# A change to a kernel

A Trainium2 kernel in raw Bass. Each change is traced through the code before it is run; then its result is given, and at the end why.

## The inputs

From the reference program:

~~~python
kernel_name = 'mk_decoder_postln_d1_seqx_r8_68d850'
~~~

The reference program's inputs, by name, type and shape:

~~~text
x: float32 [64, 64, 128]
ctx_768: float32 [64, 64, 96]
L0_attn_g1: float32 [128]
L0_attn_Wq: float32 [1024, 128]
L0_attn_Wkv: float32 [128, 128]
L0_attn_Wout: float32 [128, 1024]
L0_attn_g2: float32 [128]
L0_xattn_Wq: float32 [128, 1024]
L0_xattn_Wk: float32 [96, 1024]
L0_xattn_Wv: float32 [96, 1024]
L0_xattn_Wo: float32 [1024, 128]
L0_xattn_bo: float32 [128]
L0_ffn_Wr: float32 [8, 128]
L0_ffn_br: float32 [8]
L0_ffn_Wl1: float32 [8, 128, 512]
L0_ffn_bl1: float32 [8, 512]
L0_ffn_Wl2: float32 [8, 256, 128]
L0_ffn_bl2: float32 [8, 128]
L0_ffn_biases_N: float32 [8]
~~~

## The kernel

This version passes the check below. Parts that the changes do not touch are left out, as marked.

~~~python
from contextlib import ExitStack
import concourse.bass as bass
from concourse import mybir
F32 = mybir.dt.float32
F32R = mybir.dt.float32r
BF16 = mybir.dt.bfloat16
U32 = mybir.dt.uint32
ALU = mybir.AluOpType
ACT = mybir.ActivationFunctionType
AX = mybir.AxisListType
P = 128
D = 128
SEQ = 64
PB = P // SEQ
HEADS = 16
DH = 64
NBLK = HEADS * DH // P
HBLK = NBLK // 2
EPS = 1e-5
FUTURE = -32768.0
def later(t, n):
    return t >= n if isinstance(t, int) else True
def decoder(nc, x, ctxT, g1, wqT, wkvT, woutT, g2, xwq, xwk, xwvT, xwo, bo, wrT, br, wl1, bl1, wl2, bl2, bN, out, xbuf, zbuf):
    TOK = x.shape[0]
    T = TOK // P
    CD = ctxT.shape[0]
    NE = wrT.shape[1]
    HID = wl2.shape[2] * P
    NH = HID // P
    GT = 4
    G = T // GT
    GN = GT * P
    W = NBLK * P
    HW = W // 2
    CAP = TOK
    K2 = 2
    G_A = G - 2
    J_A = (K2 * G_A * GN - NE * (P - 1)) // P
    J = K2 * TOK // P + NE - 1
    JB = 4
    NOWHERE = 1 << 30
    ROW = D + 2
    XB = 12
    EB = 8
    YB = 8
    NVO = HEADS * D // HW
    HVO = HEADS // NVO
    ctx = ExitStack()
    with ctx:
        def sb(name, shape, dt=F32):
            return ctx.enter_context(nc.sbuf_tensor(name, shape, dt))
        def sem(name):
            return ctx.enter_context(nc.semaphore(name))
        bank = [ctx.enter_context(nc.psum_tensor(f"bank{i}", [P, 512], F32)) for i in range(8)]
        ident = sb("ident", [P, P])
        ident_b = sb("ident_b", [P, P], BF16)
        causal = sb("causal", [P, HEADS // 2, SEQ], BF16)
# ... lines 58 to 63 left out
        bo_sb = sb("bo_sb", [P, D])
        br_sb = sb("br_sb", [P, NE])
        bN_sb = sb("bN_sb", [P, NE])
        stage = sb("stage", [P, 512])
        wq_hi, wq_lo = sb("wq_hi", [P, W], F32R), sb("wq_lo", [P, W], F32R)
        wkv_sb = sb("wkv_sb", [P, 2 * DH])
        arena = sb("arena", [P, 4 * W + DH])
        wout_sb = arena[:, 0:W].rearrange("p (a d) -> p a d", a=NBLK)
        qn = arena[:, W:2 * W]
        OT = arena[:, 2 * W:3 * W].rearrange("p (a q) -> p a q", a=NBLK)
        wide = arena[:, 3 * W:4 * W + DH]
        xwq_hi, xwk_hi = sb("xwq_hi", [P, W], F32R), sb("xwk_hi", [CD, W], F32R)
        xwq_lo, xwk_lo = sb("xwq_lo", [P, W], F32R), sb("xwk_lo", [CD, W], F32R)
# ... lines 77 to 88 left out
        X = sb("X", [P, T, D])
        st = sb("st", [P, 6])
        mv = sb("mv", [P, 2, 2])
        ve = sb("ve", [P, 2, 1])
        rs = sb("rs", [P, 2, 1])
        xn = sb("xn", [P, 2, D])
        xs = sb("xs", [P, 2, D])
        yS = sb("yS", [P, D])
        yg = sb("yg", [P, D])
        vS = sb("vS", [P, 2, DH])
        xT = sb("xT", [P, 2, P])
        xT_hi, xT_lo = sb("xT_hi", [P, 2, P], F32R), sb("xT_lo", [P, 2, P], F32R)
        ssq = sb("ssq", [P, HEADS + 1])
        rq = sb("rq", [P, HEADS + 1])
        rinv = sb("rinv", [P, HEADS + 1])
        kn = sb("kn", [P, PB, DH])
        QT = sb("QT", [P, 2, NBLK, P])
        kT = sb("kT", [P, 2, P])
        KT = sb("KT", [P, 2, NBLK, P])
        VBD = sb("VBD", [P, 2, PB, NBLK, P])
        PR = sb("PR", [P, 2, W])
        PT = sb("PT", [P, W])
        L = sb("L", [P, HEADS])
# ... lines 112 to 141 left out
        before = sb("before", [P, G + 1, NE], BF16)
# ... lines 143 to 182 left out
        frs = sb("frs", [P, G, GT])
        fnb = sb("fnb", [P, G, GT])
        block = ctx.enter_context(nc.Block())
        x_first, x_rest = sem("x_first"), sem("x_rest")
        w_in, w_out, w_vo, w_cross, w_ffn = sem("w_in"), sem("w_out"), sem("w_vo"), sem("w_cross"), sem("w_ffn")
        staged, split, consts = sem("staged"), sem("split"), sem("consts")
        zeroed, w_ids = sem("zeroed"), sem("w_ids")
        slices = []
        for c in range(2):
            slices.append((wqT[:, c * HW:(c + 1) * HW], P, wq_hi[:, c * HW:(c + 1) * HW], wq_lo[:, c * HW:(c + 1) * HW]))
        for src, rows, hi, lo in ((xwq, P, xwq_hi, xwq_lo), (xwk, CD, xwk_hi, xwk_lo)):
            for c in range(2):
                cs = slice(c * HW, (c + 1) * HW)
                slices.append((src[:, cs], rows, hi[:, cs], lo[:, cs]))
        SELF_SPLITS, CROSS_SPLITS, ALL_SPLITS = 2, 6, len(slices)
        def staging(n):
            return PT[:, n * HW:(n + 1) * HW] if n < SELF_SPLITS else stage[0:slices[n][1], :]
        a = {n: sem("a_" + n) for n in (
            "stats", "rstd", "xn", "xT_ps", "xT", "xhi", "xlo", "kv", "q", "sq", "vS", "v0", "v1", "ssq", "pow",
            "cap", "qn", "kn", "knT", "kT", "qT_ps", "qT", "s", "exp", "sum", "norm", "pT_ps", "pT",
            "o", "oT", "y", "yS", "y1", "yrstd", "yn", "yr", "z1", "zrstd", "x1")}
        b = {n: sem("b_" + n) for n in (
            "vo", "vo_hi", "vo_lo", "ctx", "chi", "clo", "xs", "xT_ps", "xhi", "xlo", "q", "qT",
            "k", "kT0", "kT1", "kT2", "kT3", "u", "u0", "u1", "u2", "u3", "s", "max", "sub", "exp", "norm", "sum",
            "pT_ps", "pT", "y", "r", "rb", "z1", "zrstd", "x2")}
        f = {n: sem("f_" + n) for n in (
            "ids", "xg", "T_ps", "T", "sc_ps", "sc", "scored", "sh", "ex", "top", "picks", "picked", "before", "pos", "where",
# ... lines 210 to 215 left out
        SUM_BANK = (1, 4, 5, 0, 2, 3, 6, 7)
        def pipeline(eng, body, first, last):
            for i in range(first):
                body(i, i % 2)
            with eng.Fori(first // 2, T // 2 - 1) as j:
                body(2 * j, 0)
                body(2 * j + 1, 1)
            for i in range(T - 2, last + 1):
                body(i, i % 2)
        A_FIRST = 8
        CROSS_END = T + 3
        CONSTS = 18
        TABLE_A, TABLE_B = 15, 15
        def T_bank(g):
            return 1 if g == G - 1 else 4
        def score_bank(g):
            return 1 if g == G - 1 else 4
        def place_bank(g):
            return 1 if g == G - 1 else 4
        LATE_SENDS = {2: 2, 4: 4, 6: 5, 8: 6, 10: 7}
        LAST_SENDS = {16: 0, 19: 1, 22: 2, 24: 3, 27: 4, 30: 5, 32: 6, 34: 7}
        def T_at(g):
            return GT * g + 6
        def scores_at(g):
            return GT * g + 7
        def places_at(g):
            return GT * g + 8
        def due(i, at):
            return next((g for g in range(G - 1) if at(g) == i), None)
# ... lines 245 to 258 left out
        def sent_all(eng, groups):
            for n in range(2):
                eng.wait_ge(f[f"sent{n}"], 16 * GT * K2 * ((groups + 1 - n) // 2))
        def put_wait(eng, t):
            eng.wait_ge(hs[f"put{t % YB}"], 16 * (t // YB + 1))
# ... lines 264 to 270 left out
        def expert_numbers(eng_type, t, known):
            numbers(eng_type, e_tab, NE - 1, t, known)
        def of_tile(fn, i, q, back):
            t = i - back
            if isinstance(t, int) and not 0 <= t < J:
                return
            fn(t, (q - back) % JB)
# ... lines 278 to 282 left out
        CHUNK_BANK = (7, 2, 3, 0)
        S_BANK = (5, 6)
        def x_bank(t):
            return 0 if later(t, 2) else 1
        def first_x_bank(t):
            return 7 if later(t, 2) else 0
# ... lines 289 to 304 left out
        def has(t):
            return 0 <= t < T if isinstance(t, int) else True
        def stage_of(fn, i, p, back):
            t = i - back
            if isinstance(t, int) and not 0 <= t < T:
                return
            fn(t, (p - back) % 2)
        @block.sync
        def _(sp):
            x_v = x.rearrange("(t p) d -> p t d", p=P)
            sp.dma_start(X[:, 0:4, :], x_v[:, 0:4, :]).then_inc(x_first, 16)
            small = ((g1_sb[:, :], g1.rearrange("(p a) -> p a", a=1)), (wkv_sb[:, :], wkvT))
            for dst, src in small:
                sp.dma_start(dst, src).then_inc(w_in, 16)
            for n, (src, rows, _, _) in enumerate(slices):
                if n >= SELF_SPLITS:
                    sp.wait_ge(split, 2 * n)
                sp.dma_start(staging(n), src).then_inc(staged, 16)
                if n == 1:
                    sp.dma_start(wout_sb[:, :, :], woutT).then_inc(w_out, 16)
                    sp.dma_start(g2_sb[:, :], g2.partition_broadcast(P)).then_inc(w_out, 16)
                    sp.dma_start(X[:, 4:T, :], x_v[:, 4:T, :]).then_inc(x_rest, 16)
            sp.wait_ge(consts, CONSTS)
            sp.dma_start(xbuf.rearrange("(p a) d -> p a d", p=P),
                         blank[:, :].bitcast(F32).unsqueeze(1).broadcast_to([P, xbuf.shape[0] // P, ROW])).then_inc(w_ids, 16)
            sp.dma_start(b1_sb[:, :, :], bl1).then_inc(hs["b1"], 16)
            expert, first_row = {}, {}
            def load_rows(t, q):
                if t == J_A:
                    sent_all(sp, G)
                    sp.wait_ge(f["tableB"], TABLE_B)
                if t % EB == 0:
                    numbers(mybir.EngineType.SP, row_tab, xbuf.shape[0] - P, t, first_row)
                    expert_numbers(mybir.EngineType.SP, t, expert)
                if later(t, JB):
                    sp.wait_ge(hs["T1"], t - JB + 1)
                if later(t, XB):
                    put_wait(sp, t - XB)
                sp.dma_start(xin[:, t % XB, :], xbuf[bass.ds(first_row[t], P), :]).then_inc(hs[f"x{q}"], 16)
            def load_weights(t, q):
                if later(t, JB):
                    sp.wait_ge(hs["L1"], t - JB + 1)
                sp.dma_start(w_now[:, q, :], wl1[:, bass.ds(expert[t], 1), :].rearrange("d n h -> d (n h)"))\
                  .then_inc(hs[f"w{q}"], 16)
            def slot_tile(i, q):
                of_tile(load_rows, i, q, -4)
                of_tile(load_weights, i, q, -3)
            sent_all(sp, G_A)
            sp.wait_ge(f["tableA"], TABLE_A)
            sp.wait_ge(b["s"], 2 * (T - 1))
            for i in range(-4, J + 4):
                slot_tile(i, i % JB)
            z_v = zbuf.rearrange("(p t k) d -> p t k d", p=P, k=K2)
            out_v = out.rearrange("(t p) d -> p t d", p=P)
            for t in range(J - YB, J):
                put_wait(sp, t)
            for g in range(G):
                sp.dma_start(z_group[g], z_v[:, g * GT:(g + 1) * GT, :, :]).then_inc(o[f"z{g}"], 16)
            for g in range(G):
                sp.wait_ge(o["yo"], g + 1)
                sp.dma_start(out_v[:, g * GT:(g + 1) * GT, :], X[:, g * GT:(g + 1) * GT, :]).then_inc(o["out"], 16)
            sp.wait_ge(o["out"], 16 * G)
        @block.gpsimd
        def _(pool):
            def ln_in(t, p):
                pool.wait_ge(a["stats"], 3 * t + 3)
                nc.gpsimd.tensor_tensor(rs[:, p, :], ve[:, p, :], mhalf[:, 0:1], ALU.pow).then_inc(a["rstd"], 1)
# ... lines 372 to 423 left out
                nc.gpsimd.tensor_tensor(rq[:, :], ssq[:, :], mhalf[:, 0:HEADS + 1], ALU.pow).then_inc(a["pow"], 1)
# ... lines 425 to 429 left out
            def y_rstd(t, p):
                pool.wait_ge(a["y1"], 3 * t + 3)
                nc.gpsimd.tensor_tensor(rs2[:, :], ve2[:, :], mhalf[:, 0:1], ALU.pow).then_inc(a["yrstd"], 1)
            def z_rstd(t, p):
                pool.wait_ge(a["z1"], 3 * t + 3)
                nc.gpsimd.tensor_tensor(rs3[:, :], ve3[:, :], mhalf[:, 0:1], ALU.pow).then_inc(a["zrstd"], 1)
# ... lines 436 to 441 left out
            def body(i, p):
                if isinstance(i, int) and i == T - 1:
                    fetch(0, 0)
                    fetch(1, 1)
                stage_of(norms, i, p, 0)
                stage_of(z_rstd, i, p, 4)
                stage_of(ln_in, i, p, -2)
                stage_of(y_rstd, i, p, 3)
                stage_of(weights, i, p, 1)
# ... lines 451 to 456 left out
            def cross_tail(t, p):
                pool.wait_ge(b["z1"], 3 * t + 3)
                nc.gpsimd.tensor_tensor(rs3[:, :], ve3[:, :], mhalf[:, 0:1], ALU.pow).then_inc(b["zrstd"], 1)
# ... lines 460 to 521 left out
                nc.gpsimd.tensor_tensor(frs[:, g, :], fve[:, g, :], mhalf[:, 0:GT], ALU.pow).then_inc(o["rstd"], 1)
        @block.scalar
        def _(act):
            def x_T(t, p):
                act.wait_ge(a["xT_ps"], t + 1)
                if later(t, 2):
                    act.wait_ge(a["q"], 2 * (t - 1))
                    act.wait_ge(a["xlo"], t - 1)
                nc.scalar.activation(xT[:, p, :], bank[first_x_bank(t)][:, 0:P], ACT.Copy, scale=g1_sb[:, 0:1])\
                  .then_inc(a["xT"], 1)
                act.wait_ge(a["xT"], t + 1)
                nc.scalar.activation(xT_hi[:, p, :], xT[:, p, :], ACT.Copy).then_inc(a["xhi"], 1)
            def vo_round(c):
                act.wait_ge(b["vo"], c + 1)
                nc.scalar.activation(vo_hi[:, c, :], bank[4 + c][0:CD, :], ACT.Copy).then_inc(b["vo_hi"], 1)
            def squares(t, p):
                if later(t, 1):
                    act.wait_ge(a["ssq"], t)
                for c in range(2):
                    act.wait_ge(a["q"], 2 * t + c + 1)
                    nc.scalar.activation(wide[:, c * HW:(c + 1) * HW], bank[2 + c][:, :], ACT.Square)\
                      .then_inc(a["sq"], 1)
                act.wait_ge(a["kv"], t + 1)
                nc.scalar.activation(wide[:, W:W + DH], bank[1][:, 0:DH], ACT.Square).then_inc(a["sq"], 1)
                if later(t, 2):
                    act.wait_ge(a["v0"], t - 1)
                    act.wait_ge(a["v1"], t - 1)
                nc.scalar.activation(vS[:, p, :], bank[1][:, DH:2 * DH], ACT.Copy).then_inc(a["vS"], 1)
            def q_T(t, p):
                if later(t, 2):
                    act.wait_ge(a["s"], 2 * (t - 1))
                for c in range(2):
                    act.wait_ge(a["qT_ps"], 2 * t + c + 1)
                    nc.scalar.activation(QT[:, p, c * HBLK:(c + 1) * HBLK, :].rearrange("d a q -> d (a q)"),
                                         bank[4 + c][:, :], ACT.Copy).then_inc(a["qT"], 1)
                act.wait_ge(a["knT"], t + 1)
                nc.scalar.activation(kT[:, p, :], bank[6][:, 0:P], ACT.Copy).then_inc(a["kT"], 1)
            def k_norm(t, p):
                act.wait_ge(a["cap"], t + 1)
                if later(t, 1):
                    act.wait_ge(a["knT"], t)
                nc.scalar.activation(kn[:, :, :], bank[1][:, 0:DH].unsqueeze(1).broadcast_to([P, PB, DH]), ACT.Copy,
                                     scale=rinv[:, HEADS:HEADS + 1]).then_inc(a["kn"], 1)
            def v_bd(t, p):
                act.wait_ge(a["vS"], t + 1)
                if later(t, 2):
                    act.wait_ge(a["o"], 2 * (t - 1))
                for h in range(2):
                    v = nc.scalar.copy(VBD[h * DH:(h + 1) * DH, p, 1, 0, h * DH:(h + 1) * DH], vS[SEQ:2 * SEQ, p, :])
                v.then_inc(a["v1"], 1)
            def exp_half(t, p, c):
                if later(t, 2):
                    act.wait_ge(a["pT_ps"], 2 * (t - 1))
                act.wait_ge(a["s"], 2 * t + c + 1)
                nc.scalar.activation(PR[:, p, c * HW:(c + 1) * HW], bank[6 + c][:, :], ACT.Exp, scale=16.0)\
                  .then_inc(a["exp"], 1)
            def p_T(t, p, c):
                if later(t, 1):
                    act.wait_ge(a["o"], 2 * t)
                v = PT[:, :].rearrange("k (s a q) -> k s a q", s=PB, a=NBLK)
                act.wait_ge(a["pT_ps"], 2 * t + c + 1)
                nc.scalar.activation(v[:, :, c * HBLK:(c + 1) * HBLK, :],
                                     bank[4 + c][:, :].rearrange("k (a s q) -> k s a q", a=HBLK, s=PB),
                                     ACT.Copy).then_inc(a["pT"], 1)
            def o_T(t, p, s):
                if later(t, 1):
                    act.wait_ge(a["y"], t)
                act.wait_ge(a["o"], 2 * t + s + 1)
                nc.scalar.activation(OT[:, :, s * SEQ:(s + 1) * SEQ],
                                     bank[4 + s][:, :].rearrange("d (a q) -> d a q", a=NBLK), ACT.Copy)\
                  .then_inc(a["oT"], 1)
            def y_evac(t, p):
                act.wait_ge(a["y"], t + 1)
                if later(t, 1):
                    act.wait_ge(a["yn"], t)
                nc.scalar.activation(yS[:, :], bank[0][:, 0:D], ACT.Copy).then_inc(a["yS"], 1)
            act.dma_start(xwvT_sb[:, :, :], xwvT).then_inc(w_vo, 16)
            act.dma_start(xwo_sb[:, :, :], xwo).then_inc(w_vo, 16)
            act.dma_start(cT[:, :, :], ctxT[:, 0:2 * P].rearrange("c (a t) -> c a t", a=2)).then_inc(b["ctx"], 16)
            act.wait_ge(w_in, 32)
            act.wait_ge(zeroed, 1)
            def body(i, p):
                if isinstance(i, int) and i == 0:
                    x_T(0, 0)
                stage_of(squares, i, p, 0)
                stage_of(q_T, i, p, 1)
                stage_of(x_T, i, p, -1)
                stage_of(y_evac, i, p, 3)
                stage_of(lambda t, q: p_T(t, q, 0), i, p, 2)
                stage_of(lambda t, q: p_T(t, q, 1), i, p, 2)
                stage_of(lambda t, q: exp_half(t, q, 0), i, p, 1)
                stage_of(lambda t, q: exp_half(t, q, 1), i, p, 1)
                stage_of(k_norm, i, p, 0)
                stage_of(lambda t, q: o_T(t, q, 0), i, p, 2)
                stage_of(lambda t, q: o_T(t, q, 1), i, p, 2)
                stage_of(v_bd, i, p, 1)
                if isinstance(i, int) and i == 0:
                    for c in range(NVO):
                        vo_round(c)
            pipeline(act, body, A_FIRST, T - 1)
            def x_hi(t, p):
                act.wait_ge(b["xT_ps"], t - p + 2)
                if later(t, 2):
                    act.wait_ge(b["q"], 2 * (t - p))
                nc.scalar.activation(xT_hi[:, p, :], bank[x_bank(t)][:, p * P:(p + 1) * P], ACT.Copy)\
                  .then_inc(b["xhi"], 1)
            def c_hi(t, p):
                act.wait_ge(b["ctx"], 8 * (t - p) + 16)
                if later(t, 2):
                    act.wait_ge(b["u"], NVO * (t - 1))
                nc.scalar.activation(cT_hi[:, p, :], cT[:, p, :], ACT.Copy).then_inc(b["chi"], 1)
            def load_ctx(t):
                act.wait_ge(b["ctx"], 8 * t)
# ... lines 635 to 644 left out
            def b_exp(t, p, c):
                act.wait_ge(b["sub"], 2 * t + c + 1)
                v = PR[:, p, c * HW:(c + 1) * HW]
                nc.scalar.activation(v, v, ACT.Exp, scale=DH ** -0.5).then_inc(b["exp"], 1)
# ... lines 649 to 750 left out
                    m = nc.scalar.activation(X[:, g * GT + tt, :], bank[SUM_BANK[g]][:, tt * D:(tt + 1) * D], ACT.Identity,
                                             bias=fnb[:, g, tt:tt + 1], scale=frs[:, g, tt:tt + 1])
                m.then_inc(o["yo"], 1)
        @block.vector
        def _(dve):
            V = nc.vector
            V.memset(VBD[:, :, :, 0, :], 0.0).then_inc(zeroed, 1)
            def split_slice(n):
                _, rows, hi, lo = slices[n]
                dve.wait_ge(staged, 16 * max(n + 1, SELF_SPLITS))
                V.tensor_copy(hi, staging(n)).then_inc(split, 1)
                dve.wait_ge(split, 2 * n + 1)
                V.tensor_tensor(lo, staging(n), hi.bitcast(F32), ALU.subtract).then_inc(split, 1)
            def vo_split(c):
                dve.wait_ge(b["vo_hi"], c + 1)
                V.tensor_tensor(vo_lo[:, c, :], bank[4 + c][0:CD, :], vo_hi[:, c, :].bitcast(F32), ALU.subtract)\
                 .then_inc(b["vo_lo"], 1)
            def ln_stats(t, p):
                V.bn_stats(st[:, :], X[:, bass.ds(t, 1), :].rearrange("q a d -> q (a d)")).then_inc(a["stats"], 1)
            def ln_wait(t, p):
                dve.wait_ge(a["stats"], 3 * t + 1)
            def ln_var(t, p):
                V.bn_aggr(mv[:, p, :], st[:, :]).then_inc(a["stats"], 1)
                dve.wait_ge(a["stats"], 3 * t + 2)
                V.tensor_scalar(ve[:, p, :], mv[:, p, 1:2], EPS, None, ALU.add).then_inc(a["stats"], 1)
            def ln_a(t, p):
                ln_stats(t, p)
                ln_wait(t, p)
                ln_var(t, p)
# ... lines 780 to 785 left out
            def x_lo(t, p):
                dve.wait_ge(a["xhi"], t + 1)
                V.tensor_tensor(xT_lo[:, p, :], xT[:, p, :], xT_hi[:, p, :].bitcast(F32), ALU.subtract)\
                  .then_inc(a["xlo"], 1)
            def sums(t, p):
# ... lines 791 to 793 left out
                V.tensor_reduce(ssq[:, :], wide[:, :].rearrange("q (h d) -> q h d", d=DH), AX.X, ALU.add)\
                 .then_inc(a["ssq"], 1)
            def normalise(t, p):
                dve.wait_ge(a["pow"], t + 1)
                if later(t, 1):
                    dve.wait_ge(a["kn"], t)
                V.tensor_tensor(rinv[:, :], rq[:, :], caps[:, :], ALU.min).then_inc(a["cap"], 1)
                dve.wait_ge(a["cap"], t + 1)
                for c in range(2):
                    if later(t, 1):
                        dve.wait_ge(a["qT_ps"], 2 * t)
                    hs = slice(c * HEADS // 2, (c + 1) * HEADS // 2)
                    V.tensor_tensor(qn[:, c * HW:(c + 1) * HW].rearrange("q (h d) -> q h d", d=DH),
                                    bank[2 + c][:, :].rearrange("q (h d) -> q h d", d=DH),
                                    rinv[:, hs].unsqueeze(2).broadcast_to([P, HEADS // 2, DH]), ALU.mult)\
                     .then_inc(a["qn"], 1)
            def v_bd(t, p):
                dve.wait_ge(a["vS"], t + 1)
                if later(t, 2):
                    dve.wait_ge(a["o"], 2 * (t - 1))
                for h in range(2):
                    v = V.tensor_copy(VBD[h * DH:(h + 1) * DH, p, 0, 0, h * DH:(h + 1) * DH], vS[0:SEQ, p, :])
                v.then_inc(a["v0"], 1)
            def softmax(t, p):
                dve.wait_ge(a["exp"], 2 * (t + 1))
                v = PR[:, p, :].rearrange("q (h k) -> q h k", k=SEQ)
                V.tensor_reduce(L[:, :], v, AX.X, ALU.add).then_inc(a["sum"], 1)
                dve.wait_ge(a["sum"], 2 * t + 1)
                V.reciprocal(rL[:, p, :], L[:, :]).then_inc(a["sum"], 1)
            def y_stats(t, p):
                dve.wait_ge(a["yS"], t + 1)
                V.bn_stats(st2[:, :], yS[:, :]).then_inc(a["y1"], 1)
            def y_wait(t, p):
                dve.wait_ge(a["y1"], 3 * t + 1)
            def y_mean(t, p):
                V.bn_aggr(mv2[:, :], st2[:, :]).then_inc(a["y1"], 1)
            def y_scale(t, p):
                dve.wait_ge(a["y1"], 3 * t + 2)
                V.tensor_scalar(ve2[:, :], mv2[:, 1:2], EPS, None, ALU.add).then_inc(a["y1"], 1)
                V.scalar_tensor_tensor(out=yg[:, :], in0=yS[:, :], scalar=mv2[:, 0:1], in1=g2_sb[:, :],
                                       op0=ALU.subtract, op1=ALU.mult).then_inc(a["yn"], 1)
            def z_stats(t, p):
                dve.wait_ge(a["yrstd"], t + 1)
                if later(t, 1):
                    dve.wait_ge(a["x1"], t)
                dve.wait_ge(a["yn"], t + 1)
                V.scalar_tensor_tensor(out=r1[:, :], in0=yg[:, :], scalar=rs2[:, :],
# ... lines 841 to 844 left out
            def z_wait(t, p):
                dve.wait_ge(a["z1"], 3 * t + 1)
            def z_mean(t, p):
                V.bn_aggr(mv3[:, :], st3[:, :]).then_inc(a["z1"], 1)
            def z_var(t, p):
                dve.wait_ge(a["z1"], 3 * t + 2)
                V.tensor_scalar(ve3[:, :], mv3[:, 1:2], EPS, None, ALU.add).then_inc(a["z1"], 1)
            def tail_c(t, p):
                dve.wait_ge(a["zrstd"], t + 1)
                V.tensor_scalar(X[:, bass.ds(t, 1), :].rearrange("q a d -> q (a d)"), r1[:, :], mv3[:, 0:1],
                                rs3[:, :], ALU.subtract, ALU.mult).then_inc(a["x1"], 1)
            dve.wait_ge(x_first, 16)
            ln_a(0, 0)
# ... lines 858 to 860 left out
            for n in range(SELF_SPLITS):
                split_slice(n)
            dve.wait_ge(consts, 11)
            def body(i, p):
                if isinstance(i, int) and i == 0:
                    x_lo(0, 0)
                if isinstance(i, int) and i == 2:
                    dve.wait_ge(x_rest, 16)
                if isinstance(i, int) and i == 3:
                    dve.wait_ge(w_out, 32)
                stage_of(ln_stats, i, p, -2)
                stage_of(ln_wait, i, p, -2)
                stage_of(sums, i, p, 0)
                stage_of(ln_var, i, p, -2)
                stage_of(z_stats, i, p, 4)
                stage_of(y_stats, i, p, 3)
                if isinstance(i, int) and 2 <= 2 * i + 1 < ALL_SPLITS:
                    split_slice(2 * i + 1)
                stage_of(z_wait, i, p, 4)
                stage_of(y_wait, i, p, 3)
                stage_of(x_lo, i, p, -1)
                stage_of(z_mean, i, p, 4)
                stage_of(y_mean, i, p, 3)
                stage_of(z_var, i, p, 4)
                stage_of(y_scale, i, p, 3)
                stage_of(normalise, i, p, 0)
                stage_of(tail_c, i, p, 4)
                stage_of(ln_b, i, p, -2)
                stage_of(v_bd, i, p, 1)
                stage_of(softmax, i, p, 1)
                if isinstance(i, int) and i == 0:
                    for c in range(NVO):
                        vo_split(c)
                if isinstance(i, int) and 2 * i + 2 < ALL_SPLITS:
                    split_slice(2 * i + 2)
            pipeline(dve, body, A_FIRST, T - 1)
            def x_lo2(t, p):
                dve.wait_ge(b["xhi"], t - p + 2)
                if later(t, 2):
                    dve.wait_ge(b["q"], 2 * (t - p))
                V.tensor_tensor(xT_lo[:, p, :], bank[x_bank(t)][:, p * P:(p + 1) * P], xT_hi[:, p, :].bitcast(F32),
                                ALU.subtract).then_inc(b["xlo"], 1)
            def c_lo(t, p):
                dve.wait_ge(b["chi"], t + 1)
# ... lines 905 to 925 left out
            def b_add_y(t, p, bk=1):
                dve.wait_ge(b["y"], t + 1)
                V.tensor_tensor(r1[:, :], bank[bk][:, 0:D], X[:, bass.ds(t, 1), :].rearrange("q a d -> q (a d)"),
                                ALU.add).then_inc(b["r"], 1)
# ... lines 930 to 937 left out
                V.tensor_scalar(ve3[:, :], mv3[:, 1:2], EPS, None, ALU.add).then_inc(b["z1"], 1)
            def b_tail_b(t, p):
                dve.wait_ge(b["zrstd"], t + 1)
                V.tensor_scalar(X[:, bass.ds(t, 1), :].rearrange("q a d -> q (a d)"), r2[:, :], mv3[:, 0:1],
                                rs3[:, :], ALU.subtract, ALU.mult).then_inc(b["x2"], 1)
# ... lines 943 to 995 left out
            V.tensor_scalar(before[:, 0, :], eoff[:, :], 1.0 / P, None, ALU.mult).then_inc(f["before"], 1)
# ... lines 997 to 1016 left out
            def score_top(g):
                dve.wait_ge(f["scored"], 2 * g + 1)
                for k in range(GT):
                    V.max(top[:, k, :], scb[:, k, :]).then_inc(f["top"], 1)
# ... lines 1021 to 1042 left out
                V.tensor_tensor(before[:, g + 1, :], before[:, g, :], here[:, :], ALU.add).then_inc(f["before"], 1)
# ... lines 1044 to 1122 left out
            def table_b_tiles():
                dve.wait_ge(f["tableB"], 1)
                V.tensor_tensor(over[:, :, :], n_tok[:, :].unsqueeze(2).broadcast_to([P, NE, T]),
                                steps[:, :].unsqueeze(1).broadcast_to([P, NE, T]), ALU.is_gt).then_inc(f["tableB"], 1)
# ... lines 1127 to 1243 left out
            def out_shift(g):
                dve.wait_ge(o["rstd"], g + 1)
                V.scalar_tensor_tensor(out=fnb[:, g, :], in0=fmv[:, g, :, 0], scalar=-1.0, in1=frs[:, g, :],
                                       op0=ALU.mult, op1=ALU.mult).then_inc(o["nb"], 1)
# ... lines 1248 to 1253 left out
        def _(pe):
            M = nc.tensor.matmul
            def three(out_, l_hi, l_lo, r_hi, r_lo):
                M(out_, l_hi, r_lo, start=True, stop=False)
                M(out_, l_lo, r_hi, start=False, stop=False)
                return M(out_, l_hi, r_hi, start=False, stop=True)
            def x_T(t, p):
                pe.wait_ge(a["xn"], t + 1)
                if later(t, 1):
                    pe.wait_ge(a["xT"], t)
                if later(t, 3):
                    pe.wait_ge(a["exp"], 2 * (t - 2))
                nc.tensor.transpose(bank[first_x_bank(t)][:, 0:P], xn[:, p, :], ident[:, :]).then_inc(a["xT_ps"], 1)
            def qkv(t, p):
                pe.wait_ge(a["xT"], t + 1)
                pe.wait_ge(a["xlo"], t + 1)
                for c in range(2):
                    if later(t, 1):
                        pe.wait_ge(a["qn"], 2 * (t - 1) + c + 1)
                    s = slice(c * HW, (c + 1) * HW)
                    three(bank[2 + c][:, :], xT_hi[:, p, :], xT_lo[:, p, :], wq_hi[:, s], wq_lo[:, s])\
                        .then_inc(a["q"], 1)
                if later(t, 1):
                    pe.wait_ge(a["kn"], t)
                M(bank[1][:, 0:2 * DH], xT[:, p, :], wkv_sb[:, :], start=True, stop=True).then_inc(a["kv"], 1)
            def qk_T(t, p):
                for c in range(2):
                    pe.wait_ge(a["qn"], 2 * t + c + 1)
                    if later(t, 2):
                        pe.wait_ge(a["oT"], 2 * (t - 2) + c + 1)
                    for k in range(HBLK):
                        blk = c * HBLK + k
                        m = nc.tensor.transpose(bank[4 + c][:, k * P:(k + 1) * P], qn[:, blk * P:(blk + 1) * P],
                                                ident[:, :])
                    m.then_inc(a["qT_ps"], 1)
                pe.wait_ge(a["kn"], t + 1)
                if later(t, 1):
                    pe.wait_ge(a["exp"], 2 * t - 1)
                nc.tensor.transpose(bank[6][:, 0:P], kn[:, :, :].rearrange("q s d -> q (s d)"), ident[:, :])\
                  .then_inc(a["knT"], 1)
            def scores(t, p):
                pe.wait_ge(a["kT"], t + 1)
                pe.wait_ge(a["qT"], 2 * t + 2)
                if later(t, 1):
                    pe.wait_ge(a["exp"], 2 * t)
                pe.wait_ge(a["xT"], T if isinstance(t, int) and t + 3 >= T else t + 3)
                for h in range(2):
                    M(bank[6 + h][:, :], ident_b[:, :], causal[:, :, :].rearrange("q h k -> q (h k)"), start=True, stop=False)
                for k in range(NBLK):
                    for h in range(2):
                        r = slice(h * DH, (h + 1) * DH)
                        for s in range(PB):
                            m = M(bank[6 + h][s * SEQ:(s + 1) * SEQ, k * SEQ:(k + 1) * SEQ],
                                  QT[r, p, k, s * SEQ:(s + 1) * SEQ], kT[r, p, s * SEQ:(s + 1) * SEQ],
                                  start=False, stop=(k == NBLK - 1))
                        if k == NBLK - 1:
                            m.then_inc(a["s"], 1)
            def p_T(t, p, c):
                pe.wait_ge(a["norm"], t + 1)
                if isinstance(t, int) and t + 1 >= T:
                    pe.wait_ge(a["qT"], 2 * T)
                else:
                    pe.wait_ge(a["qT"], 2 * (t + 1) + c + 1)
                for k in range(HBLK):
                    blk = c * HBLK + k
                    m = nc.tensor.transpose(bank[4 + c][:, k * P:(k + 1) * P], PR[:, p, blk * P:(blk + 1) * P],
                                            ident[:, :])
                m.then_inc(a["pT_ps"], 1)
            def values(t, p, s):
                pe.wait_ge(a["pT"], 2 * (t + 1))
                pe.wait_ge(a["v0"], t + 1)
                pe.wait_ge(a["v1"], t + 1)
                M(bank[4 + s][:, :], VBD[:, p, s, 0, :], PT[:, s * HW:(s + 1) * HW], start=True, stop=True)\
                    .then_inc(a["o"], 1)
            def project(t, p):
                pe.wait_ge(a["oT"], 2 * (t + 1))
                if later(t, 1):
                    pe.wait_ge(a["yS"], t)
                for k in range(NBLK):
                    m = M(bank[0][:, 0:D], OT[:, k, :], wout_sb[:, k, :], start=(k == 0), stop=(k == NBLK - 1))
                m.then_inc(a["y"], 1)
            pe.wait_ge(consts, 11)
            def vo_product():
                pe.wait_ge(w_vo, 32)
                for c in range(NVO):
                    r = slice(c % 2 * DH, (c % 2 + 1) * DH)
                    for k in range(HVO):
                        blk = 2 * k + c // 2
                        m = M(bank[4 + c][0:CD, k * D:(k + 1) * D], xwvT_sb[r, blk, :], xwo_sb[r, blk, :],
                              start=True, stop=True)
                    m.then_inc(b["vo"], 1)
            def body(i, p):
                if isinstance(i, int) and i == 0:
                    x_T(0, 0)
                    pe.wait_ge(w_in, 32)
                    pe.wait_ge(split, 2 * SELF_SPLITS)
                    pe.wait_ge(zeroed, 1)
                if isinstance(i, int) and i == 3:
                    pe.wait_ge(w_out, 32)
                stage_of(qkv, i, p, 0)
                if isinstance(i, int) and i == 0:
                    vo_product()
                if isinstance(i, int) and i == 1:
                    pe.wait_ge(b["vo_lo"], NVO)
                stage_of(qk_T, i, p, 1)
                stage_of(x_T, i, p, -1)
                stage_of(project, i, p, 3)
                stage_of(lambda t, q: p_T(t, q, 0), i, p, 2)
                stage_of(lambda t, q: p_T(t, q, 1), i, p, 2)
                stage_of(scores, i, p, 1)
                stage_of(lambda t, q: values(t, q, 0), i, p, 2)
                stage_of(lambda t, q: values(t, q, 1), i, p, 2)
            pipeline(pe, body, A_FIRST, T - 1)
            def bx_T(t, p):
                pe.wait_ge(b["xs"], t + 1)
                if p == 0 and later(t, 1):
                    pe.wait_ge(b["kT3"], t // 2)
                if isinstance(t, int) and t == 2:
                    pe.wait_ge(a["yS"], T)
                nc.tensor.transpose(bank[x_bank(t)][:, p * P:(p + 1) * P], xs[:, p, :], ident[:, :])\
                  .then_inc(b["xT_ps"], 1)
            def pair_product(t, c, hi, lo, r_hi, r_lo):
                for k in range(2):
                    s = slice((2 * c + k) * P, (2 * c + k + 1) * P)
# ... lines 1378 to 1385 left out
            def b_k(t, c):
                pe.wait_ge(b["clo"], t + 2)
                pe.wait_ge(b["qT"], 2 * t + c + 1)
                pair_product(t, c, xwk_hi, xwk_lo, cT_hi, cT_lo).then_inc(b["k"], 1)
# ... lines 1390 to 1465 left out
            def cross(i, p):
# ... lines 1467 to 1501 left out
                        b_uv(i, 1, c)
                if isinstance(i, int) and i == 0:
                    pe.wait_ge(b["kT3"], 1)
                    for c in range(2):
                        p_T(T - 1, 1, c)
                    project(T - 2, 0)
                    for c in range(2):
                        values(T - 1, 1, c)
                    project(T - 1, 1)
            pe.wait_ge(a["kn"], T)
            bx_T(0, 0)
            bx_T(1, 1)
            body(T, 0)
            pe.wait_ge(a["oT"], 2 * (T - 1))
            pe.wait_ge(a["exp"], 2 * T)
            pe.wait_ge(split, 2 * CROSS_SPLITS)
            def x_T_slot(t, q):
# ... lines 1519 to 1521 left out
                if later(t, 1):
                    pe.wait_ge(hs["xT"], t)
                nc.tensor.transpose(bank[0][:, 0:P], xin[:, t % XB, 0:D], ident[:, :]).then_inc(hs["T1"], 1)
            def layer1(t, q):
# ... lines 1526 to 1578 left out
def kernel(x, ctx_768, L0_attn_g1, L0_attn_Wq, L0_attn_Wkv, L0_attn_Wout, L0_attn_g2, L0_xattn_Wq, L0_xattn_Wk,
# ... lines 1580 to 1615 left out
    args = [nc.dram_tensor(f"in_{n}", v.shape, F32, kind="ExternalInput").ap() for n, v in arrays.items()]
    out = nc.dram_tensor("out", (B * S, width), F32, kind="ExternalOutput").ap()
    rows = NE * B * S + 8 * P
    xbuf = nc.dram_tensor("xbuf", (rows, width + 2), F32, kind="Internal").ap()
    zbuf = nc.dram_tensor("zbuf", (2 * B * S, width), F32, kind="Internal").ap()
# ... lines 1621 to 1624 left out
~~~

## The check

Each version is built for the chip and then run in the instruction-level simulator with its race detector on. The run must end, and the outputs must be finite and agree with the reference within bounds. A version can fail by a data race, a semaphore race, a deadlock, NaN or inf, wrong values, a read of memory that it has not written, or a refusal by the build. The simulator fills memory that was never written with NaN and refuses most reads of bytes that still belong to an earlier tile. The race detector takes semaphore waits and drains, with what follows from them, as order. Queue order serves between TensorE's matmuls and transposes, except in the row-tile case below; on another engine it does not order a compute instruction's write after an earlier compute instruction's read, whatever the distance. It also counts as data races, when nothing orders them, two engines on one PSUM bank and 32-partition quadrant, reads included; two matmuls from different row tiles of one tiling mode into one bank and quadrant; and two Pool instructions in which different Q7 cores both read or both write the same 16 partitions, the cores being counted from each operand's start partition. A wait on an engine's compute instruction covers its earlier compute instructions. Most reads of SBUF or PSUM bytes last written under another tensor's name are refused, padding included.

## Change 1, to the kernel above

~~~diff
--- before.py
+++ after.py
@@ -67,6 +67,7 @@
         stage = sb("stage", [P, 512])
         wq_hi, wq_lo = sb("wq_hi", [P, W], F32R), sb("wq_lo", [P, W], F32R)
         wkv_sb = sb("wkv_sb", [P, 2 * DH])
+        wout_swap = sb("wout_swap", [P, NBLK, D])
         arena = sb("arena", [P, 4 * W + DH])
         wout_sb = arena[:, 0:W].rearrange("p (a d) -> p a d", a=NBLK)
         qn = arena[:, W:2 * W]
@@ -93,9 +94,11 @@
         rs = sb("rs", [P, 2, 1])
         xn = sb("xn", [P, 2, D])
         xs = sb("xs", [P, 2, D])
+        yA = sb("yA", [P, D])
         yS = sb("yS", [P, D])
         yg = sb("yg", [P, D])
-        vS = sb("vS", [P, 2, DH])
+        kvS = sb("kvS", [P, 2, (1 + PB) * DH])
+        vS = sb("vS", [P, 2, PB, DH])
         xT = sb("xT", [P, 2, P])
         xT_hi, xT_lo = sb("xT_hi", [P, 2, P], F32R), sb("xT_lo", [P, 2, P], F32R)
         ssq = sb("ssq", [P, HEADS + 1])
@@ -186,7 +189,7 @@
         x_first, x_rest = sem("x_first"), sem("x_rest")
         w_in, w_out, w_vo, w_cross, w_ffn = sem("w_in"), sem("w_out"), sem("w_vo"), sem("w_cross"), sem("w_ffn")
         staged, split, consts = sem("staged"), sem("split"), sem("consts")
-        zeroed, w_ids = sem("zeroed"), sem("w_ids")
+        w_ids = sem("w_ids")
         slices = []
         for c in range(2):
             slices.append((wqT[:, c * HW:(c + 1) * HW], P, wq_hi[:, c * HW:(c + 1) * HW], wq_lo[:, c * HW:(c + 1) * HW]))
@@ -198,9 +201,9 @@
         def staging(n):
             return PT[:, n * HW:(n + 1) * HW] if n < SELF_SPLITS else stage[0:slices[n][1], :]
         a = {n: sem("a_" + n) for n in (
-            "stats", "rstd", "xn", "xT_ps", "xT", "xhi", "xlo", "kv", "q", "sq", "vS", "v0", "v1", "ssq", "pow",
-            "cap", "qn", "kn", "knT", "kT", "qT_ps", "qT", "s", "exp", "sum", "norm", "pT_ps", "pT",
-            "o", "oT", "y", "yS", "y1", "yrstd", "yn", "yr", "z1", "zrstd", "x1")}
+            "stats", "rstd", "xn", "xT_ps", "xT", "xhi", "xlo", "kv", "q", "sq", "vS", "ssq", "pow",
+            "kvS", "cap", "qn", "kn", "knT", "kT", "qT_ps", "qT", "s", "exp", "sum", "norm", "pT_ps", "pT",
+            "o", "oT", "y", "yA", "yS", "y1", "yrstd", "yn", "yr", "z1", "zrstd", "x1")}
         b = {n: sem("b_" + n) for n in (
             "vo", "vo_hi", "vo_lo", "ctx", "chi", "clo", "xs", "xT_ps", "xhi", "xlo", "q", "qT",
             "k", "kT0", "kT1", "kT2", "kT3", "u", "u0", "u1", "u2", "u3", "s", "max", "sub", "exp", "norm", "sum",
@@ -322,6 +325,8 @@
                 sp.dma_start(staging(n), src).then_inc(staged, 16)
                 if n == 1:
                     sp.dma_start(wout_sb[:, :, :], woutT).then_inc(w_out, 16)
+                    sp.dma_start(wout_swap[0:DH, :, :], woutT[DH:P, :, :]).then_inc(w_out, 16)
+                    sp.dma_start(wout_swap[DH:P, :, :], woutT[0:DH, :, :]).then_inc(w_out, 16)
                     sp.dma_start(g2_sb[:, :], g2.partition_broadcast(P)).then_inc(w_out, 16)
                     sp.dma_start(X[:, 4:T, :], x_v[:, 4:T, :]).then_inc(x_rest, 16)
             sp.wait_ge(consts, CONSTS)
@@ -544,9 +549,9 @@
                 act.wait_ge(a["kv"], t + 1)
                 nc.scalar.activation(wide[:, W:W + DH], bank[1][:, 0:DH], ACT.Square).then_inc(a["sq"], 1)
                 if later(t, 2):
-                    act.wait_ge(a["v0"], t - 1)
-                    act.wait_ge(a["v1"], t - 1)
-                nc.scalar.activation(vS[:, p, :], bank[1][:, DH:2 * DH], ACT.Copy).then_inc(a["vS"], 1)
+                    act.wait_ge(a["vS"], t - 1)
+                    act.wait_ge(a["kn"], t - 1)
+                nc.scalar.activation(kvS[:, p, :], bank[1][:, 0:(1 + PB) * DH], ACT.Copy).then_inc(a["kvS"], 1)
             def q_T(t, p):
                 if later(t, 2):
                     act.wait_ge(a["s"], 2 * (t - 1))
@@ -560,15 +565,15 @@
                 act.wait_ge(a["cap"], t + 1)
                 if later(t, 1):
                     act.wait_ge(a["knT"], t)
-                nc.scalar.activation(kn[:, :, :], bank[1][:, 0:DH].unsqueeze(1).broadcast_to([P, PB, DH]), ACT.Copy,
+                act.wait_ge(a["kvS"], t + 1)
+                nc.scalar.activation(kn[:, :, :], kvS[:, p, 0:DH].unsqueeze(1).broadcast_to([P, PB, DH]), ACT.Copy,
                                      scale=rinv[:, HEADS:HEADS + 1]).then_inc(a["kn"], 1)
-            def v_bd(t, p):
-                act.wait_ge(a["vS"], t + 1)
+            def v_keep(t, p):
+                act.wait_ge(a["kvS"], t + 1)
                 if later(t, 2):
                     act.wait_ge(a["o"], 2 * (t - 1))
-                for h in range(2):
-                    v = nc.scalar.copy(VBD[h * DH:(h + 1) * DH, p, 1, 0, h * DH:(h + 1) * DH], vS[SEQ:2 * SEQ, p, :])
-                v.then_inc(a["v1"], 1)
+                nc.scalar.activation(vS[:, p, :, :].rearrange("k s d -> k (s d)"), kvS[:, p, DH:(1 + PB) * DH], ACT.Copy)\
+                  .then_inc(a["vS"], 1)
             def exp_half(t, p, c):
                 if later(t, 2):
                     act.wait_ge(a["pT_ps"], 2 * (t - 1))
@@ -585,21 +590,20 @@
                                      ACT.Copy).then_inc(a["pT"], 1)
             def o_T(t, p, s):
                 if later(t, 1):
-                    act.wait_ge(a["y"], t)
+                    act.wait_ge(a["y"], 2 * t)
                 act.wait_ge(a["o"], 2 * t + s + 1)
                 nc.scalar.activation(OT[:, :, s * SEQ:(s + 1) * SEQ],
                                      bank[4 + s][:, :].rearrange("d (a q) -> d a q", a=NBLK), ACT.Copy)\
                   .then_inc(a["oT"], 1)
             def y_evac(t, p):
-                act.wait_ge(a["y"], t + 1)
-                if later(t, 1):
-                    act.wait_ge(a["yn"], t)
-                nc.scalar.activation(yS[:, :], bank[0][:, 0:D], ACT.Copy).then_inc(a["yS"], 1)
+                act.wait_ge(a["y"], 2 * (t + 1))
+                if later(t, 1):
+                    act.wait_ge(a["yS"], t)
+                nc.scalar.activation(yA[:, :], bank[0][:, 0:D], ACT.Copy).then_inc(a["yA"], 1)
             act.dma_start(xwvT_sb[:, :, :], xwvT).then_inc(w_vo, 16)
             act.dma_start(xwo_sb[:, :, :], xwo).then_inc(w_vo, 16)
             act.dma_start(cT[:, :, :], ctxT[:, 0:2 * P].rearrange("c (a t) -> c a t", a=2)).then_inc(b["ctx"], 16)
             act.wait_ge(w_in, 32)
-            act.wait_ge(zeroed, 1)
             def body(i, p):
                 if isinstance(i, int) and i == 0:
                     x_T(0, 0)
@@ -614,7 +618,7 @@
                 stage_of(k_norm, i, p, 0)
                 stage_of(lambda t, q: o_T(t, q, 0), i, p, 2)
                 stage_of(lambda t, q: o_T(t, q, 1), i, p, 2)
-                stage_of(v_bd, i, p, 1)
+                stage_of(v_keep, i, p, 1)
                 if isinstance(i, int) and i == 0:
                     for c in range(NVO):
                         vo_round(c)
@@ -754,7 +758,6 @@
         @block.vector
         def _(dve):
             V = nc.vector
-            V.memset(VBD[:, :, :, 0, :], 0.0).then_inc(zeroed, 1)
             def split_slice(n):
                 _, rows, hi, lo = slices[n]
                 dve.wait_ge(staged, 16 * max(n + 1, SELF_SPLITS))
@@ -807,19 +810,17 @@
                                     bank[2 + c][:, :].rearrange("q (h d) -> q h d", d=DH),
                                     rinv[:, hs].unsqueeze(2).broadcast_to([P, HEADS // 2, DH]), ALU.mult)\
                      .then_inc(a["qn"], 1)
-            def v_bd(t, p):
-                dve.wait_ge(a["vS"], t + 1)
-                if later(t, 2):
-                    dve.wait_ge(a["o"], 2 * (t - 1))
-                for h in range(2):
-                    v = V.tensor_copy(VBD[h * DH:(h + 1) * DH, p, 0, 0, h * DH:(h + 1) * DH], vS[0:SEQ, p, :])
-                v.then_inc(a["v0"], 1)
             def softmax(t, p):
                 dve.wait_ge(a["exp"], 2 * (t + 1))
                 v = PR[:, p, :].rearrange("q (h k) -> q h k", k=SEQ)
                 V.tensor_reduce(L[:, :], v, AX.X, ALU.add).then_inc(a["sum"], 1)
                 dve.wait_ge(a["sum"], 2 * t + 1)
                 V.reciprocal(rL[:, p, :], L[:, :]).then_inc(a["sum"], 1)
+            def y_take(t, p):
+                dve.wait_ge(a["yA"], t + 1)
+                if later(t, 1):
+                    dve.wait_ge(a["yn"], t)
+                V.tensor_tensor(yS[:, :], bank[1][:, 2 * D:3 * D], yA[:, :], ALU.add).then_inc(a["yS"], 1)
             def y_stats(t, p):
                 dve.wait_ge(a["yS"], t + 1)
                 V.bn_stats(st2[:, :], yS[:, :]).then_inc(a["y1"], 1)
@@ -867,10 +868,11 @@
                 if isinstance(i, int) and i == 2:
                     dve.wait_ge(x_rest, 16)
                 if isinstance(i, int) and i == 3:
-                    dve.wait_ge(w_out, 32)
+                    dve.wait_ge(w_out, 64)
                 stage_of(ln_stats, i, p, -2)
                 stage_of(ln_wait, i, p, -2)
                 stage_of(sums, i, p, 0)
+                stage_of(y_take, i, p, 3)
                 stage_of(ln_var, i, p, -2)
                 stage_of(z_stats, i, p, 4)
                 stage_of(y_stats, i, p, 3)
@@ -886,7 +888,6 @@
                 stage_of(normalise, i, p, 0)
                 stage_of(tail_c, i, p, 4)
                 stage_of(ln_b, i, p, -2)
-                stage_of(v_bd, i, p, 1)
                 stage_of(softmax, i, p, 1)
                 if isinstance(i, int) and i == 0:
                     for c in range(NVO):
@@ -1259,6 +1260,10 @@
                 return M(out_, l_hi, r_hi, start=False, stop=True)
             def x_T(t, p):
                 pe.wait_ge(a["xn"], t + 1)
+                if not isinstance(t, int):
+                    pe.wait_ge(a["kvS"], t)
+                    pe.wait_ge(a["oT"], 2 * (t - 3))
+                    pe.wait_ge(a["yS"], t - 4)
                 if later(t, 1):
                     pe.wait_ge(a["xT"], t)
                 if later(t, 3):
@@ -1274,8 +1279,15 @@
                     three(bank[2 + c][:, :], xT_hi[:, p, :], xT_lo[:, p, :], wq_hi[:, s], wq_lo[:, s])\
                         .then_inc(a["q"], 1)
                 if later(t, 1):
-                    pe.wait_ge(a["kn"], t)
-                M(bank[1][:, 0:2 * DH], xT[:, p, :], wkv_sb[:, :], start=True, stop=True).then_inc(a["kv"], 1)
+                    pe.wait_ge(a["kvS"], t)
+                if later(t, 4):
+                    pe.wait_ge(a["yS"], t - 3)
+                M(bank[1][:, 0:DH], xT[:, p, :], wkv_sb[:, 0:DH], start=True, stop=True)
+                for s in range(PB):
+                    for h in range(2):
+                        m = M(bank[1][h * DH:(h + 1) * DH, (1 + s) * DH:(2 + s) * DH], xT[:, p, s * SEQ:(s + 1) * SEQ],
+                              wkv_sb[:, DH:2 * DH], start=True, stop=True)
+                m.then_inc(a["kv"], 1)
             def qk_T(t, p):
                 for c in range(2):
                     pe.wait_ge(a["qn"], 2 * t + c + 1)
@@ -1292,13 +1304,17 @@
                 nc.tensor.transpose(bank[6][:, 0:P], kn[:, :, :].rearrange("q s d -> q (s d)"), ident[:, :])\
                   .then_inc(a["knT"], 1)
             def scores(t, p):
+                pe.wait_ge(consts, 11)
                 pe.wait_ge(a["kT"], t + 1)
                 pe.wait_ge(a["qT"], 2 * t + 2)
                 if later(t, 1):
                     pe.wait_ge(a["exp"], 2 * t)
                 pe.wait_ge(a["xT"], T if isinstance(t, int) and t + 3 >= T else t + 3)
                 for h in range(2):
-                    M(bank[6 + h][:, :], ident_b[:, :], causal[:, :, :].rearrange("q h k -> q (h k)"), start=True, stop=False)
+                    r = slice(h * DH, (h + 1) * DH)
+                    for s in range(PB):
+                        M(bank[6 + h][s * SEQ:(s + 1) * SEQ, :], ident_b[r, r],
+                          causal[r, :, :].rearrange("q h k -> q (h k)"), start=True, stop=False)
                 for k in range(NBLK):
                     for h in range(2):
                         r = slice(h * DH, (h + 1) * DH)
@@ -1319,19 +1335,35 @@
                     m = nc.tensor.transpose(bank[4 + c][:, k * P:(k + 1) * P], PR[:, p, blk * P:(blk + 1) * P],
                                             ident[:, :])
                 m.then_inc(a["pT_ps"], 1)
-            def values(t, p, s):
+            def values(t, p):
+                pe.wait_ge(consts, 11)
                 pe.wait_ge(a["pT"], 2 * (t + 1))
-                pe.wait_ge(a["v0"], t + 1)
-                pe.wait_ge(a["v1"], t + 1)
-                M(bank[4 + s][:, :], VBD[:, p, s, 0, :], PT[:, s * HW:(s + 1) * HW], start=True, stop=True)\
-                    .then_inc(a["o"], 1)
+                pe.wait_ge(a["vS"], t + 1)
+                for s in range(PB):
+                    for h in range(2):
+                        r = slice(h * DH, (h + 1) * DH)
+                        half = s if h == 0 else 1 - s
+                        m = M(bank[4 + h][half * DH:(half + 1) * DH, :], vS[r, p, s, :], PT[r, s * HW:(s + 1) * HW],
+                              start=True, stop=True)
+                        if s == PB - 1:
+                            m.then_inc(a["o"], 1)
             def project(t, p):
-                pe.wait_ge(a["oT"], 2 * (t + 1))
-                if later(t, 1):
+                if isinstance(t, int):
+                    pe.wait_ge(a["oT"], 2 * (t + 1))
+                    pe.wait_ge(a["kvS"], min(t + 4, T))
                     pe.wait_ge(a["yS"], t)
+                if isinstance(t, int) and t == T - 3:
+                    pe.wait_ge(b["xlo"], 2)
+                lo, hi = slice(0, DH), slice(DH, P)
+                even, odd = slice(0, SEQ), slice(SEQ, 2 * SEQ)
                 for k in range(NBLK):
-                    m = M(bank[0][:, 0:D], OT[:, k, :], wout_sb[:, k, :], start=(k == 0), stop=(k == NBLK - 1))
-                m.then_inc(a["y"], 1)
+                    g = dict(start=(k == 0), stop=(k == NBLK - 1))
+                    M(bank[0][0:SEQ, 0:D], OT[lo, k, even], wout_sb[lo, k, :], **g)
+                    m0 = M(bank[0][SEQ:P, 0:D], OT[lo, k, odd], wout_swap[lo, k, :], **g)
+                    M(bank[1][0:SEQ, 2 * D:3 * D], OT[hi, k, odd], wout_sb[hi, k, :], **g)
+                    m1 = M(bank[1][SEQ:P, 2 * D:3 * D], OT[hi, k, even], wout_swap[hi, k, :], **g)
+                m0.then_inc(a["y"], 1)
+                m1.then_inc(a["y"], 1)
             pe.wait_ge(consts, 11)
             def vo_product():
                 pe.wait_ge(w_vo, 32)
@@ -1347,9 +1379,8 @@
                     x_T(0, 0)
                     pe.wait_ge(w_in, 32)
                     pe.wait_ge(split, 2 * SELF_SPLITS)
-                    pe.wait_ge(zeroed, 1)
                 if isinstance(i, int) and i == 3:
-                    pe.wait_ge(w_out, 32)
+                    pe.wait_ge(w_out, 64)
                 stage_of(qkv, i, p, 0)
                 if isinstance(i, int) and i == 0:
                     vo_product()
@@ -1361,8 +1392,7 @@
                 stage_of(lambda t, q: p_T(t, q, 0), i, p, 2)
                 stage_of(lambda t, q: p_T(t, q, 1), i, p, 2)
                 stage_of(scores, i, p, 1)
-                stage_of(lambda t, q: values(t, q, 0), i, p, 2)
-                stage_of(lambda t, q: values(t, q, 1), i, p, 2)
+                stage_of(values, i, p, 2)
             pipeline(pe, body, A_FIRST, T - 1)
             def bx_T(t, p):
                 pe.wait_ge(b["xs"], t + 1)
@@ -1505,10 +1535,10 @@
                     for c in range(2):
                         p_T(T - 1, 1, c)
                     project(T - 2, 0)
-                    for c in range(2):
-                        values(T - 1, 1, c)
+                    values(T - 1, 1)
                     project(T - 1, 1)
-            pe.wait_ge(a["kn"], T)
+            pe.wait_ge(a["kvS"], T)
+            pe.wait_ge(a["yS"], T - 3)
             bx_T(0, 0)
             bx_T(1, 1)
             body(T, 0)
~~~

### Trace

1. The diff, in order.
 - New SBUF: `wout_swap`, `yA`, `kvS`; `vS` becomes [P, 2, PB, DH].
 - Semaphores: `zeroed`, `v0`, `v1` go; `kvS`, `yA` come.
 - SP adds two `wout_swap` loads on `w_out`.
 - ACT `squares` copies 192 columns of bank 1 to `kvS`; `k_norm` reads `kvS`; `v_keep` replaces `v_bd`.
 - ACT `o_T` and `y_evac` count `y` in twos; `y_evac` writes `yA`; the `zeroed` wait goes.
 - DVE loses the VBD memset and `v_bd`, gains `y_take` (bank 1 columns 256:384 plus `yA`), and waits `w_out` 64.
 - PE: `x_T` has extra waits in the loop; `qkv` writes K and four V blocks in bank 1; `scores`, `values` and `project` use 64-row tiles; the tail waits change.

2. Does `kvS` hold V in the needed layout? K fills bank 1 columns 0:64. Each V matmul has 64 tokens of sequence s as stationary columns and writes partition half h, columns 64+64s. So both halves hold V of both sequences, columns 64:192. `kvS` copies 0:192, all written. `v_keep` gives `vS[r, p, s, :]` = V of sequence s, keys on half h. The repeated `start=True` clears bits, not data, as the Trainium skill's PSUM page states, and none of these accumulates. Correct.

3. Do `values` and `project` agree on the permutation? PT rows 0:64 are the even 64-column blocks of PR, 64:128 the odd ones; columns are (s, a, q). Bank 4 gets h=0: half 0 is s=0, half 1 is s=1. Bank 5 gets h=1: half 0 is s=1, half 1 is s=0. `o_T` puts bank 4 in OT's "even" columns, bank 5 in "odd".
 - Bank 0 rows 0:64: `OT[lo, k, even]` is (h0, s0) with wout's low rows.
 - Bank 0 rows 64:128: `OT[lo, k, odd]` is (h1, s1) with `wout_swap[lo]`, which is wout's high rows.
 - Bank 1 rows 0:64: `OT[hi, k, odd]` is (h1, s0) with high rows.
 - Bank 1 rows 64:128: `OT[hi, k, even]` is (h0, s1) with `wout_swap[hi]`, wout's low rows.
 Each sequence gets both parities once, and `y_take` adds the banks. Values correct.

4. Do row tiles share a bank? `scores` sends row tile h to bank 6+h only; `values` sends h to 4+h; `project` sends lo to bank 0, hi to bank 1. Among these three, no pair of 64-row tiles shares one. The mask now multiplies `ident_b[r, r]` by `causal[r]` and writes it to half s; that requires causal to repeat every 64 partitions. Its construction is left out, but each half holds one 64-token sequence, so the same triangle is implied. Each `start=True` clears only its own half of its bank, before that half accumulates.

5. Semaphore order of `o` and `y`. `o` rises on (s=1, h=0), then (s=1, h=1), so 2t+1 means bank 4 and 2t+2 bank 5. Matmuls complete in program order, says the TensorE page. `y` rises on m0 and m1; both readers wait for the pair's total. Good.

6. Is bank 1 free of conflicts between PE, ACT and DVE? First trips: at i=3, `qkv(3)` waits `kvS` 3. `project(0)` waits `kvS >= 4`, so ACT's last read of kv(3) is done; the Square read precedes it and is covered. `y_take(0)` follows `yA >= 1`, hence both halves of `y`. At i=4, kv waits `yS >= 1`, so the DVE read is over before PE writes or ACT reads bank 1 again. `k_norm` no longer reads bank 1, so dropping the `kn` wait is sound.

7. In the `Fori`, `project` has no waits. At i=10, `x_T` has t=11 and precedes it: `kvS >= 11` is kv(10); `oT >= 16` is tiles to 7, and project is t=7; `yS >= 7` is tiles to 6. These equal what the integer branch asks. The switch is consistent: for i=0..7 and from T-2 both are integers; for the loop both are symbolic.

8. Buffers. `kvS[:, p]` is rewritten after `vS` and `kn` reach t-1, the two readers of tile t-2. `vS[:, p]` waits `o >= 2(t-1)`. `yA` waits `yS >= t`. `yS` waits `yn >= t`, which follows the earlier `bn_stats`. OT waits `y >= 2t`. All closed.

9. Does the added waiting close a cycle? At body i: kv(i) needs y_take(i-4), issued in DVE body i-1. `squares(i)` opens ACT's body and gives kvS(i). Then PE `x_T(i+1)`, `project(i-3)`; ACT `q_T`, `x_T`, `y_evac(i-3)`; DVE `y_take(i-3)` after `sums(i)`. Before it, PE's `xn(i+1)` comes from body i-1, and `oT` of i-3 from ACT body i-1. `k_norm(i)`, which needs DVE's later `normalise(i)`, stands after `y_evac` on ACT. No cycle.

10. The tail. Before `bx_T(0)` writes bank 1, PE waits `kvS >= T` and `yS >= T-3`; y_take(T-4) belongs to DVE body T-1. `project(T-3)` waits `b["xlo"] >= 2`, so both readers of the transposes in bank 1 are done. Would ACT or DVE issue `x_hi`/`x_lo2` only after their body(T), which contains `y_evac(T-3)`/`y_take(T-3)`? Then it would hang. Those calls are left out. PE issues both transposes before body(T), which agrees with early evacuation but does not prove it. `bx_T(2)` waits `yS >= T`, so y_take(T-1) ends before what follows it on PE. `cross` and DVE's tail calls are partly left out.

11. Removed `zeroed` and VBD. `values` no longer reads VBD; the memset covered only block 0, already partly overwritten with V, so a later user could not rely on zeros. Whether hidden lines read it is not shown.

12. Legality and space. `y_take` has one PSUM input; the ACT copies keep partitions; the 64-column tiles start at 0 or 64. `wout_swap` is filled on both halves, and PE and DVE wait for all four `w_out` DMAs (64). Growth is 4096+512+1536+512 = 6656 bytes per partition; the total cannot be formed since hidden tensors are unknown.

13. Weighing. Values, banks and counts close on the printed lines. The riskiest new access is `project` into bank 1 beside kv, closed by the `kvS` and `yS` waits, in the loop through `x_T`. Left over are the hidden tail order and the space total. The forecast is a pass.

Verdict before the run: it passes the check (chance of passing: 72 in 100).

### Result

The version passed the check.

## Why change 1 passed

A near version was refused by the build:

~~~text
AssertionError: matmul: the stationary operand (lhsT) lowers to [[256, 128], [0, 2], [1, 64]], which must be a [K, M] pattern with exactly one free dimension (got 3 dims including the partition dim); slice or rearrange lhsT so its free dims merge (the compiler back end: "RHS AP can only have one free dimension")
  line 222, in pipeline: body(i, i % 2)
  line 1378, in body: stage_of(qkv, i, p, 0)
  line 314, in stage_of: fn(t, (p - back) % 2)
  line 1283, in qkv: m = M(bank[1][:, (1 + s) * DH:(2 + s) * DH],
~~~

From that version to this one:

~~~diff
--- before.py
+++ after.py
@@ -1261,4 +1261,8 @@
             def x_T(t, p):
                 pe.wait_ge(a["xn"], t + 1)
+                if not isinstance(t, int):
+                    pe.wait_ge(a["kvS"], t)
+                    pe.wait_ge(a["oT"], 2 * (t - 3))
+                    pe.wait_ge(a["yS"], t - 4)
                 if later(t, 1):
                     pe.wait_ge(a["xT"], t)
@@ -1281,7 +1285,7 @@
                 M(bank[1][:, 0:DH], xT[:, p, :], wkv_sb[:, 0:DH], start=True, stop=True)
                 for s in range(PB):
-                    m = M(bank[1][:, (1 + s) * DH:(2 + s) * DH],
-                          xT[:, p, s * SEQ:(s + 1) * SEQ].unsqueeze(1).broadcast_to([P, 2, SEQ]), wkv_sb[:, DH:2 * DH],
-                          start=True, stop=True)
+                    for h in range(2):
+                        m = M(bank[1][h * DH:(h + 1) * DH, (1 + s) * DH:(2 + s) * DH], xT[:, p, s * SEQ:(s + 1) * SEQ],
+                              wkv_sb[:, DH:2 * DH], start=True, stop=True)
                 m.then_inc(a["kv"], 1)
             def qk_T(t, p):
@@ -1301,4 +1305,5 @@
                   .then_inc(a["knT"], 1)
             def scores(t, p):
+                pe.wait_ge(consts, 11)
                 pe.wait_ge(a["kT"], t + 1)
                 pe.wait_ge(a["qT"], 2 * t + 2)
@@ -1332,4 +1337,5 @@
                 m.then_inc(a["pT_ps"], 1)
             def values(t, p):
+                pe.wait_ge(consts, 11)
                 pe.wait_ge(a["pT"], 2 * (t + 1))
                 pe.wait_ge(a["vS"], t + 1)
@@ -1343,7 +1349,7 @@
                             m.then_inc(a["o"], 1)
             def project(t, p):
-                pe.wait_ge(a["oT"], 2 * (t + 1))
-                pe.wait_ge(a["kvS"], T if isinstance(t, int) and t + 4 > T else t + 4)
-                if later(t, 1):
+                if isinstance(t, int):
+                    pe.wait_ge(a["oT"], 2 * (t + 1))
+                    pe.wait_ge(a["kvS"], min(t + 4, T))
                     pe.wait_ge(a["yS"], t)
                 if isinstance(t, int) and t == T - 3:
~~~

The easiest place to break is the new V product in `qkv`. Both partition halves of bank 1 must receive the same 64 V rows of sequence s, so that `vS[r, p, s, :]` later sits on the row half of `PT[r, ...]` for h = 0 and h = 1.

The near version did this in one matmul by broadcasting the stationary operand: `xT[:, p, s * SEQ:(s + 1) * SEQ].unsqueeze(1).broadcast_to([P, 2, SEQ])`. The message prints its pattern, [[256, 128], [0, 2], [1, 64]]: after the partition dim come a step-0 dim of 2 and a dim of 64, which cannot merge. The deciding rule comes from the message: lhsT must be a [K, M] pattern with exactly one free dimension.

This version loops `for h in range(2)` and passes the plain slice `xT[:, p, s * SEQ:(s + 1) * SEQ]`, one free dim of 64. The output `bank[1][h * DH:(h + 1) * DH, (1 + s) * DH:(2 + s) * DH]` starts at partition 0 or 64. The four matmuls, with K's, fill columns 0:192, all that `kvS` copies. The increment stays on the last, `m.then_inc(a["kv"], 1)`, and the TensorE page has matmuls complete in program order. Each has `start=True` and none accumulates, so the repeated clearing of bits costs nothing.

On a chip. No chip run of this version is shown, and a pass in the simulator leaves that open.

The trace in hindsight. Steps 2 and 6 carried the forecast: the V layout in bank 1, and the `kvS` and `yS` waits around it. Step 12 looked at where the 64-column tiles start but not at the number of free dims of lhsT, the point on which the near version was refused.

Step 11 is false in "so a later user could not rely on zeros". The old `v_bd` wrote only the diagonal 64 by 64 blocks, so the off-diagonal zeros of block 0 stayed, and the old `values` relied on them.

Step 4's repeating mask, step 10's tail order and step 12's space total rested on left-out lines. The pass settles all three for the check, and also that no hidden line needed the removed memset.

To carry over. When a matmul's result must land on two partition halves, count the free dims of the stationary operand after any broadcast: a step-0 dim that cannot merge is refused by the build, while one matmul per half with a plain slice is accepted.
